# A change to a kernel

A Trainium2 kernel in Tile for eight cores. Each change is traced through the code before it is run; then its result is given, and at the end why.

## The inputs

From the reference program:

~~~python
kernel_name = 'mk_xattn_seq_d1_seqx_r4_669047'
~~~

The reference program's inputs, by name, type and shape, before any split over the cores:

~~~text
x: bfloat16 [32, 256, 320]
ctx_2048: bfloat16 [32, 120, 512]
fside_S_0: bfloat16 [256]
L0_xattn_W_q: bfloat16 [320, 320]
L0_xattn_W_k: bfloat16 [512, 320]
L0_xattn_W_v: bfloat16 [512, 320]
L0_xattn_W_k_ip: bfloat16 [512, 320]
L0_xattn_W_v_ip: bfloat16 [512, 320]
L0_xattn_W_out: bfloat16 [320, 320]
L0_xattn_b_out: bfloat16 [320]
~~~

## The kernel

This version passes the check below.

~~~python
import numpy as np
import concourse.bass as bass
from concourse import mybir
from concourse.kernels.custom_comms.operand import get_peer_info
from concourse.libnrt import PhysicalAddress, logical_to_physical_core_id
AF = mybir.ActivationFunctionType
ALU = mybir.AluOpType
AX = mybir.AxisListType
BF = mybir.dt.bfloat16
F32 = mybir.dt.float32
NB, S, C, T, TX, E, H = 4, 256, 320, 120, 116, 512, 20
def input_shard_spec():
    c = ("core_a", "core_b", "hbm")
    return {"x": (c, None, None), "ctx_2048": (c, None, None)}
def _const_tables():
    p = np.arange(128)
    tab = np.zeros((128, 34), np.float32)
    for hl in range(8):
        tab[:, hl * 4 : 4 + hl * 4] = (p // 16 == hl)[:, None]
    tab[:, 32] = (p % 32) < 16
    tab[:, 33] = (p % 32) >= 16
    return tab
def kernel(tc, ins, outs):
    nc = tc.nc
    x, ctx, fs = ins["x"], ins["ctx_2048"], ins["fside_S_0"]
    wq, wk, wv = ins["L0_xattn_W_q"], ins["L0_xattn_W_k"], ins["L0_xattn_W_v"]
    wki, wvi = ins["L0_xattn_W_k_ip"], ins["L0_xattn_W_v_ip"]
    wo, bo = ins["L0_xattn_W_out"], ins["L0_xattn_b_out"]
    out = outs[0]
    tab_d = nc.inline_tensor(_const_tables(), name="tab")
    ET = mybir.EngineType
    LO, HI = float(2.0**-60), float(2.0**60)
    LAST = NB - 1
    with (
        tc.sbuf_pool(name="const", bufs=1) as cp,
        tc.sbuf_pool(name="pp", bufs=10) as ppool,
        tc.sbuf_pool(name="small", bufs=2) as sm,
        tc.psum_pool(name="psS", bufs=2) as psS,
        tc.psum_pool(name="psU", bufs=2) as psU,
        tc.psum_pool(name="psW", bufs=2) as psW,
    ):
        tab = cp.tile([128, 34], F32, name="tabs")
        hm = tab[:, 0:32]
        idn = cp.tile([128, 128], BF, name="idn")
        ones = cp.tile([128, 128], BF, name="ones")
        xs = cp.tile([128, 8, 384], BF, name="xs")
        ctxs = cp.tile([128, NB, E], BF, name="ctxs")
        Wq = cp.tile([128, 3, 384], BF, name="Wq")
        Wk = cp.tile([128, 4, 384], BF, name="Wk")
        Wv = cp.tile([128, 4, C], BF, name="Wv")
        Wki = cp.tile([128, 4, 384], BF, name="Wki")
        Wvi = cp.tile([128, 4, 384], BF, name="Wvi")
        Wo = cp.tile([128, 3, C], BF, name="Wo")
        Wpc = cp.tile([128, NB, C], BF, name="Wpc")
        bob = cp.tile([128, C], BF, name="bob")
        msk = cp.tile([128, 2], BF, name="msk")
        mh = cp.tile([128, 1], F32, name="mh")
        msk32 = cp.tile([128, 2], F32, name="msk32")
        xT = cp.tile([128, NB, 3, S], BF, name="xT")
        qT = cp.tile([128, NB, 3, S], BF, name="qT")
        ctxT = cp.tile([128, NB, 4, T], BF, name="ctxT")
        kE = cp.tile([128, NB, 3, TX], BF, name="kE")
        kO = cp.tile([128, NB, 3, TX], BF, name="kO")
        G = cp.tile([128, NB, T], BF, name="G")
        V = cp.tile([128, NB, H, 21], BF, name="V")
        rnip = cp.tile([128, 16], F32, name="rnip")
        ipx = cp.tile([16, E], BF, name="ipx")
        ipT = cp.tile([128, 4, 16], BF, name="ipT")
        kipb = cp.tile([128, 3, NB, 32], BF, name="kipb")
        vipb = cp.tile([128, 3, NB, 80], BF, name="vipb")
        aip = cp.tile([128, NB, 2, 80], F32, name="aip")
        comb = [cp.tile([128, 2, 512], BF, name=f"comb{i}") for i in range(2)]
        res = cp.tile([128, 8, C], BF, name="res")
        gath = cp.tile([128, NB, 7, 2 * C], BF, name="gath")
        rmx = cp.tile([128, 2, 2, H], F32, name="rmx")
        rmn = cp.tile([128, 2, 2, H], F32, name="rmn")
        good = cp.tile([128, 4 * H], BF, name="good")
        goodb = cp.tile([128, 4 * H], BF, name="goodb")
        flag = cp.tile([1, 1], F32, name="flag")
        flags = cp.tile([1, 8], F32, name="flags")
        fsum = cp.tile([1, 1], F32, name="fsum")
        fint = cp.tile([1, 1], mybir.dt.int32, name="fint")
        xsf = xs[:].rearrange("p q c -> p (q c)")[:, 0 : 8 * C]
        res2 = xsf.rearrange("p (q c) -> p q c", c=C)
        gath2 = cp.tile([128, 7, 8 * C], BF, name="gath2")
        def kview(w):
            return w[:, :].rearrange("(k p) c -> p k c", p=128)
        def load_x(b, eng):
            eng.dma_start(
                out=xs[:, 2 * b : 2 * b + 2, 0:C],
                in_=x[b].rearrange("(st p) c -> p st c", p=128),
            )
        nc.scalar.dma_start(out=ctxs[0:T, 0, :], in_=ctx[0])
        load_x(0, nc.sync)
        nc.scalar.dma_start(out=Wk[:, :, 0:C], in_=kview(wk))
        nc.sync.dma_start(out=Wq[:, 0:2, 0:C], in_=kview(wq[0:256, :]))
        nc.sync.dma_start(out=Wq[0:64, 2, 0:C], in_=wq[256:320, :])
        nc.sync.dma_start(out=tab[:], in_=tab_d[:, :])
        nc.scalar.preload_act_table_set("natural_log_exp_and_others")
        warm = cp.tile([128, 512], BF, name="warm")
        nc.vector.memset(warm[:], 0.0)
        nc.gpsimd.memset(idn[:], 0.0)
        nc.gpsimd.affine_select(
            out=idn[:],
            in_=idn[:],
            compare_op=ALU.not_equal,
            fill=1.0,
            base=0,
            pattern=[[-1, 128]],
            channel_multiplier=1,
        )
        nc.vector.memset(xs[:, 0:2, C:384], 0.0)
        nc.vector.memset(Wk[:, :, C:384], 0.0)
        nc.gpsimd.memset(Wq[:, :, C:384], 0.0)
        nc.gpsimd.memset(Wq[64:128, 2, :], 0.0)
        nc.gpsimd.memset(xs[:, 2:8, C:384], 0.0)
        nc.sync.dma_start(out=ctxs[0:T, 1, :], in_=ctx[1])
        load_x(1, nc.sync)
        for b in range(NB):
            nc.sync.dma_start(out=ipx[4 * b : 4 * b + 4, :], in_=ctx[b, TX:T, :])
        nc.sync.dma_start(out=Wki[:, :, 0:C], in_=kview(wki))
        nc.sync.dma_start(out=Wvi[:, :, 0:C], in_=kview(wvi))
        nc.sync.dma_start(out=Wv[:], in_=kview(wv))
        nc.sync.dma_start(out=Wo[:, 0:2, :], in_=kview(wo[0:256, :]))
        nc.sync.dma_start(out=Wo[0:64, 2, :], in_=wo[256:320, :])
        nc.sync.dma_start(out=msk[:], in_=fs[:].rearrange("(st p) -> p st", p=128))
        for b in range(NB):
            nc.sync.dma_start(out=Wpc[80:81, b, :], in_=bo[:].unsqueeze(0))
        for b in (2, 3):
            nc.sync.dma_start(out=ctxs[0:T, b, :], in_=ctx[b])
            load_x(b, nc.sync)
        nc.gpsimd.memset(ones[:], 1.0)
        nc.gpsimd.memset(mh[:], -0.5)
        nc.gpsimd.memset(Wki[:, :, C:384], 0.0)
        nc.gpsimd.memset(Wvi[:, :, C:384], 0.0)
        nc.gpsimd.memset(rmx[:], 1.0)
        nc.gpsimd.memset(rmn[:], 1.0)
        nc.gpsimd.memset(vipb[:], 0.0)
        nc.gpsimd.memset(V[:, :, :, 16:17], 1.0)
        for cb in comb:
            nc.gpsimd.memset(cb[:, :, 320:384], 0.0)
            nc.gpsimd.memset(cb[:, :, 465:512], 0.0)
            nc.gpsimd.memset(cb[:, :, 464:465], 1.0)
        nc.gpsimd.tensor_copy(msk32[:], msk[:])
        def wtile(shape, dt, name):
            return psW.tile(shape, dt, name=name, tag="W")
        def utile(shape, dt, name):
            return psU.tile(shape, dt, name=name, tag="U")
        def prep_ctxT(b):
            ct = wtile([128, 4, 128], BF, "ct")
            for k in range(4):
                nc.tensor.transpose(
                    ct[:, k, 0:T], ctxs[0:T, b, k * 128 : (k + 1) * 128], idn[0:T, 0:T]
                )
            yield
            nc.scalar.copy(ctxT[:, b, :, :], ct[:, :, 0:T])
        def prep_xT(b):
            xt = wtile([128, 3, S], BF, "xt")
            for k in range(3):
                for st in range(2):
                    nc.tensor.transpose(
                        xt[:, k, st * 128 : (st + 1) * 128],
                        xs[:, 2 * b + st, k * 128 : (k + 1) * 128],
                        idn[:],
                    )
            yield
            nc.vector.tensor_copy(xT[:, b, :, :], xt[:])
        def prep_q(b, js, eng="act"):
            qp = wtile([128, 2, S], F32, "qp")
            for i, j in enumerate(js):
                for k in range(3):
                    nc.tensor.matmul(
                        qp[:, i, :],
                        lhsT=Wq[:, k, j * 128 : (j + 1) * 128],
                        rhs=xT[:, b, k, :],
                        start=k == 0,
                        stop=k == 2,
                    )
            yield
            dst = qT[:, b, js[0] : js[-1] + 1, :]
            if eng == "act":
                nc.scalar.mul(dst, qp[:, 0 : len(js), :], 0.25)
            else:
                nc.vector.tensor_scalar(dst, qp[:, 0 : len(js), :], 0.25, None, op0=ALU.mult)
        def prep_kG(b, js=(0, 1, 2), withG=True, split=False):
            kp = wtile([128, 4, 128], F32, "kp")
            n = len(js)
            for i, j in enumerate(js):
                for k in range(4):
                    nc.tensor.matmul(
                        kp[:, i, 0:T],
                        lhsT=Wk[:, k, j * 128 : (j + 1) * 128],
                        rhs=ctxT[:, b, k, :],
                        start=k == 0,
                        stop=k == 3,
                    )
            if withG:
                for k in range(4):
                    nc.tensor.matmul(
                        kp[0:T, 3, 0:T],
                        lhsT=ctxT[:, b, k, :],
                        rhs=ctxT[:, b, k, :],
                        start=k == 0,
                        stop=k == 3,
                    )
            yield
            sj = slice(js[0], js[-1] + 1)
            nc.scalar.mul(kE[:, b, sj, :], kp[:, 0:n, 0:TX], tab[:, 32:33])
            if split:
                nc.vector.tensor_scalar(
                    kO[:, b, sj, :], kp[:, 0:n, 0:TX], tab[:, 33:34], None, op0=ALU.mult
                )
            else:
                nc.scalar.mul(kO[:, b, sj, :], kp[:, 0:n, 0:TX], tab[:, 33:34])
            if withG:
                nc.scalar.copy(G[0:TX, b, :], kp[0:TX, 3, 0:T])
        def prep_vc(b):
            nc.gpsimd.tensor_tensor(
                V[0:TX, b, :, 17:21],
                G[0:TX, b, TX:T].unsqueeze(1).to_broadcast([TX, H, 4]),
                rnip[0:TX, 4 * b : 4 * b + 4].unsqueeze(1).to_broadcast([TX, H, 4]),
                op=ALU.mult,
            )
            yield
        def prep_v(b):
            vp = wtile([128, 512], F32, "vp")
            for k in range(4):
                nc.tensor.matmul(
                    vp[0:TX, 0:C],
                    lhsT=ctxT[:, b, k, 0:TX],
                    rhs=Wv[:, k, :],
                    start=k == 0,
                    stop=k == 3,
                )
            yield
            nc.scalar.copy(
                V[0:TX, b, :, 0:16], vp[0:TX, 0:C].rearrange("p (h d) -> p h d", d=16)
            )
        def prep_rnip():
            junk = sm.tile([16, E], BF, name="junk", bufs=1)
            n2 = sm.tile([16, 1], F32, name="n2", bufs=1)
            nc.scalar.activation(junk[:], ipx[:], AF.Square, accum_out=n2[:])
            rn = sm.tile([16, 1], F32, name="rn", bufs=1)
            nc.vector.tensor_scalar(n2[:], n2[:], 1e-24, None, op0=ALU.max)
            nc.gpsimd.tensor_tensor(rn[:], n2[:], mh[0:16], op=ALU.pow)
            dg = sm.tile([16, 16], F32, name="dg", bufs=1)
            nc.vector.tensor_scalar(
                dg[:], idn[0:16, 0:16], rn[:, 0:1], 0.5, op0=ALU.mult, op1=ALU.mult
            )
            on32 = sm.tile([16, 128], F32, name="on32", bufs=1)
            nc.gpsimd.memset(on32[:], 1.0)
            yield
            rp = wtile([128, 512], F32, "rp")
            nc.tensor.matmul(rp[:, 0:16], lhsT=on32[:], rhs=dg[:], start=True, stop=True)
            yield
            nc.vector.tensor_copy(rnip[:], rp[:, 0:16])
        def prep_ipT():
            it = wtile([128, 4, 16], BF, "it")
            for k in range(4):
                nc.tensor.transpose(
                    it[:, k, :], ipx[:, k * 128 : (k + 1) * 128], idn[0:16, 0:16]
                )
            yield
            nc.vector.tensor_copy(ipT[:], it[:])
        def prep_ip(which):
            W = (Wki, Wvi)[which]
            ip = wtile([128, 512], F32, "ip")
            for j in range(3):
                for k in range(4):
                    nc.tensor.matmul(
                        ip[:, j * 16 : (j + 1) * 16],
                        lhsT=W[:, k, j * 128 : (j + 1) * 128],
                        rhs=ipT[:, k, :],
                        start=k == 0,
                        stop=k == 3,
                    )
            yield
            for j in range(3):
                nh = 8 if j < 2 else 4
                dst = (
                    kipb[:, j, :, 0 : 4 * nh]
                    if which == 0
                    else vipb[:, j, :, 32 * j : 32 * j + 4 * nh]
                )
                nc.vector.tensor_tensor(
                    dst.rearrange("p b (h n) -> p b h n", n=4),
                    ip[:, j * 16 : (j + 1) * 16]
                    .rearrange("p (b n) -> p b n", n=4)
                    .unsqueeze(2)
                    .to_broadcast([128, NB, nh, 4]),
                    hm[:, 0 : 4 * nh]
                    .rearrange("p (h n) -> p h n", n=4)
                    .unsqueeze(1)
                    .to_broadcast([128, NB, nh, 4]),
                    op=ALU.mult,
                )
        def prep_wa(b):
            wp = wtile([128, 512], F32, "wp")
            for j in range(3):
                kk = 128 if j < 2 else 64
                nc.tensor.matmul(
                    wp[0:80, 0:C],
                    lhsT=vipb[0:kk, j, b, :],
                    rhs=Wo[0:kk, j, :],
                    start=j == 0,
                    stop=j == 2,
                )
            for st in range(2):
                for j in range(3):
                    n = 32 if j < 2 else 16
                    o = C + st * 80 + j * 32
                    nc.tensor.matmul(
                        wp[:, o : o + n],
                        lhsT=qT[:, b, j, st * 128 : (st + 1) * 128],
                        rhs=kipb[:, j, b, 0:n],
                        start=True,
                        stop=True,
                    )
            yield
            nc.scalar.copy(Wpc[0:80, b, :], wp[0:80, 0:C])
            nc.scalar.copy(
                aip[:, b, :, :], wp[:, C : C + 160].rearrange("p (s f) -> p s f", s=2)
            )
        def heat(n, mk=None):
            hp = (mk or utile)([128, 512], F32, "hp")
            for _ in range(n):
                nc.tensor.matmul(
                    hp[:], lhsT=warm[:, 0:128], rhs=warm[:], start=True, stop=True
                )
        Pa, Wa, Pt, St, Sp = {}, {}, {}, {}, {}
        def unit_heads(b, u):
            if b < LAST or u == 2:
                u = 4 if b == LAST else u
                return [
                    (4 * u + h, st, (slice(None), h, slice(st * 128, st * 128 + 128)))
                    for h in range(4)
                    for st in range(2)
                ]
            st, r0 = u // 3, 2 * ((u % 3) % 2)
            return [
                (2 * (4 * jj + r0 + i) + pr, st, (slice(None), 2 * i + jj, slice(pr * 128, pr * 128 + 128)))
                for i in range(2)
                for jj in range(2)
                for pr in range(2)
            ]
        def unit_S(b, u):
            sp = psS.tile([128, 2, 2, S], F32, name="sp", tag="S")
            if b < LAST or u == 2:
                uu = 4 if b == LAST else u
                for pr in range(2):
                    for i in range(2):
                        slot = 2 * uu + i
                        j, rg = slot // 4, 32 * (slot % 4)
                        nc.tensor.matmul(
                            sp[0:TX, i, pr, :],
                            lhsT=(kE, kO)[pr][rg : rg + 32, b, j, :],
                            rhs=qT[rg : rg + 32, b, j, :],
                            start=True,
                            stop=True,
                        )
            else:
                st, r0 = u // 3, 2 * ((u % 3) % 2)
                for jj in range(2):
                    for pr in range(2):
                        for i in range(2):
                            rg = 32 * (r0 + i)
                            nc.tensor.matmul(
                                sp[0:TX, i, jj, pr * 128 : pr * 128 + 128],
                                lhsT=(kE, kO)[pr][rg : rg + 32, b, jj, :],
                                rhs=qT[rg : rg + 32, b, jj, st * 128 : st * 128 + 128],
                                start=True,
                                stop=True,
                            )
            Sp[b, u] = sp
        def unit_exp(b, u):
            P = ppool.tile([128, 4, S], BF, name="P")
            po = P[0:TX]
            if b < LAST or u == 2:
                po = po.rearrange("p (i r) s -> p i r s", r=2)
            else:
                po = po.rearrange("p (i r) s -> p i r s", i=2)
            nc.scalar.activation(po, Sp[b, u][0:TX], AF.Exp)
            Pt[b, u] = P
            for h, st, ix in unit_heads(b, u):
                Pa[b, h, st] = P[(slice(0, TX),) + ix[1:]]
        def unit_U(b, u, heads=None):
            P = Pt[b, u]
            W = ppool.tile([128, 4, S], BF, name="W", bufs=9)
            for i in range(2):
                up = psU.tile([128, 2, S], F32, name="up", tag="U")
                nc.tensor.matmul(
                    up[0:TX],
                    lhsT=G[0:TX, b, 0:TX],
                    rhs=P[0:TX, 2 * i : 2 * i + 2, :],
                    start=True,
                    stop=True,
                )
                nc.vector.tensor_tensor(
                    W[0:TX, 2 * i : 2 * i + 2, :],
                    up[0:TX],
                    P[0:TX, 2 * i : 2 * i + 2, :],
                    op=ALU.mult,
                )
            for h, st, ix in heads or unit_heads(b, u):
                Wa[b, h, st] = W[(slice(0, TX),) + ix[1:]]
        def new_stats(b):
            for nm, sh in (("lu", [128, 2, 2, H]), ("rq", [128, 2, H]),
                           ("g", [128, 2, H, 4]), ("gm", [128, 2, H]), ("es", [128, 2, H])):
                St[b, nm] = sm.tile(sh, F32, name=nm)
        def pv_mm(b, pv, st, hs, off=0):
            for h in hs:
                o = h * 22 + off
                nc.tensor.matmul(
                    pv[:, o : o + 21],
                    lhsT=Pa[b, h, st],
                    rhs=V[0:TX, b, h, :],
                    start=True,
                    stop=True,
                )
                nc.tensor.matmul(
                    pv[:, o + 21 : o + 22],
                    lhsT=Wa[b, h, st],
                    rhs=ones[0:TX, 0:1],
                    start=True,
                    stop=True,
                )
        def norms(b, pvv, ss, pool, later=False):
            lu, rq = St[b, "lu"], St[b, "rq"]
            rl, qm = lu[:, 0, ss, :], lu[:, 1, ss, :]
            rq = rq[:, ss, :]
            nc.vector.tensor_scalar(qm, pvv[:, :, :, 21], 1e-38, None, op0=ALU.max)
            if pool:
                nc.gpsimd.tensor_tensor(
                    rq, qm, mh[:].unsqueeze(2).to_broadcast([128, ss.stop - ss.start, H]), op=ALU.pow
                )
            else:
                nc.scalar.activation(rq, qm, AF.Ln)
                nc.scalar.activation(rq, rq, AF.Exp, scale=-0.5)
            nc.vector.reciprocal(rl, pvv[:, :, :, 16])
            def fin():
                nc.vector.scalar_tensor_tensor(
                    rq, in0=rl, scalar=1e12, in1=rq, op0=ALU.mult, op1=ALU.min
                )
            if later:
                return fin
            fin()
        def fin_pv(b, st):
            if st == 0:
                new_stats(b)
                St[b, "pvs"] = sm.tile([128, 2, 440], F32, name="pvs")
            pv = wtile([128, 512], F32, "pv")
            pv_mm(b, pv, st, range(H))
            yield
            nc.scalar.copy(St[b, "pvs"][:, st, :], pv[:, 0:440])
        def fin_pvc(b, h0, h1, sts=(0, 1)):
            if h0 == 0:
                new_stats(b)
                St[b, "pvs"] = sm.tile([128, 2, 440], F32, name="pvs")
            nh = h1 - h0
            pv = wtile([128, 512], F32, "pv")
            for i, st in enumerate(sts):
                pv_mm(b, pv, st, range(h0, h1), (i * nh - h0) * 22)
            yield
            ss = slice(sts[0], sts[-1] + 1)
            nc.scalar.copy(
                St[b, "pvs"][:, ss, h0 * 22 : h1 * 22],
                pv[:, 0 : len(sts) * nh * 22].rearrange("p (s f) -> p s f", s=len(sts)),
            )
        def fin_st1(b, pool=False):
            norms(b, St[b, "pvs"][:].rearrange("p s (h e) -> p s h e", e=22), slice(0, 2), pool)
            if b != LAST - 1:
                check_acc(b)
            yield
        def fin_st2(b, eng):
            lu, rq, g = (St[b, nm] for nm in ("lu", "rq", "g"))
            pvv = St[b, "pvs"][:].rearrange("p s (h e) -> p s h e", e=22)
            eng.tensor_tensor(
                g[:], pvv[:, :, :, 17:21], rq[:].unsqueeze(3).to_broadcast([128, 2, H, 4]), op=ALU.mult
            )
            gf = g[:].rearrange("p s h n -> p s (h n)")
            eng.tensor_tensor(gf, gf, aip[:, b, :, :], op=ALU.add)
            rl = lu[:, 0]
            if b == LAST - 1:
                yield
                rl2 = sm.tile([128, 2, H], F32, name="rl2", bufs=1)
                nc.scalar.copy(rl2[:], rl)
                rl = rl2
            for st in range(2):
                nc.gpsimd.tensor_tensor(
                    comb[b % 2][:, st, 0:C].rearrange("p (h d) -> p h d", d=16),
                    pvv[:, st, :, 0:16],
                    rl[:, st, :].unsqueeze(2).to_broadcast([128, H, 16]),
                    op=ALU.mult,
                )
            yield
        def fin_ch1b(b, eng):
            g, gm = St[b, "g"], St[b, "gm"]
            nc.vector.tensor_reduce(gm[:], g[:], axis=AX.X, op=ALU.max)
            eng.tensor_tensor(
                g[:], g[:], gm[:].unsqueeze(3).to_broadcast([128, 2, H, 4]), op=ALU.subtract
            )
            yield
        def check_acc(b):
            lu = St[b, "lu"]
            nc.vector.tensor_tensor(rmx[:], rmx[:], lu[:], op=ALU.max)
            nc.vector.tensor_tensor(rmn[:], rmn[:], lu[:], op=ALU.min)
        def fin_ch1(b, eng, ss=slice(0, 2)):
            g, gm = St[b, "g"][:, ss], St[b, "gm"][:, ss]
            gf = g.rearrange("p s h n -> p s (h n)")
            eng.tensor_tensor(gf, gf, aip[:, b, ss, :], op=ALU.add)
            yield
            nc.vector.tensor_reduce(gm, g, axis=AX.X, op=ALU.max)
            eng.tensor_tensor(
                g, g, gm.unsqueeze(3).to_broadcast([128, ss.stop - ss.start, H, 4]), op=ALU.subtract
            )
        def fin_ch2(b, eng, ss=slice(0, 2), mid=None):
            n = ss.stop - ss.start
            g, es = St[b, "g"][:, ss], St[b, "es"][:, ss]
            nc.scalar.activation(g, g, AF.Exp)
            nc.vector.tensor_reduce(es, g, axis=AX.X, op=ALU.add)
            nc.vector.reciprocal(es, es)
            if mid:
                mid()
            if eng is nc.vector and n == 1:
                nc.vector.scalar_tensor_tensor(
                    comb[b % 2][:, ss, 384:464].rearrange("p s (h n) -> p s h n", n=4),
                    in0=es.unsqueeze(3).to_broadcast([128, n, H, 4]),
                    scalar=msk32[:, ss],
                    in1=g,
                    op0=ALU.mult,
                    op1=ALU.mult,
                )
                return
            eng.tensor_tensor(
                es, es, msk[:, ss].unsqueeze(2).to_broadcast([128, n, H]), op=ALU.mult
            )
            eng.tensor_tensor(
                comb[b % 2][:, ss, 384:464].rearrange("p s (h n) -> p s h n", n=4),
                g,
                es.unsqueeze(3).to_broadcast([128, n, H, 4]),
                op=ALU.mult,
            )
            yield
        def fin_tp(b, act=False):
            cb = comb[b % 2]
            tp = wtile([128, 2, 4, 128], BF, "tp")
            for st in range(2):
                for k in range(3):
                    nc.tensor.transpose(
                        tp[:, st, k, :], cb[:, st, k * 128 : (k + 1) * 128], idn[:]
                    )
                nc.tensor.transpose(tp[:, st, 3, :], cb[:, st, 384:512], idn[:])
            yield
            ts = sm.tile([128, 2, 4, 128], BF, name="ts")
            (nc.scalar.copy if act else nc.vector.tensor_copy)(ts[:], tp[:])
            St[b, "tsA"] = ts[:, :, 0:3, :]
            St[b, "tsB"] = ts[:, :, 3, :]
        def fin_tph(b, st, act=False, mk=None, hot=0):
            cb = comb[b % 2]
            tp = (mk or wtile)([128, 4, 128], BF, "tph")
            for k in range(4):
                for _ in range(hot if k == 3 else 0):
                    nc.tensor.transpose(tp[:, 3, :], idn[:], idn[:])
                nc.tensor.transpose(tp[:, k, :], cb[:, st, k * 128 : (k + 1) * 128], idn[:])
            yield
            ts = sm.tile([128, 4, 128], BF, name="tsh")
            (nc.scalar.copy if act else nc.vector.tensor_copy)(ts[:], tp[:])
            St[b, "ts", st] = ts
        def fin_tpA(b, sts=(0, 1), act=False, mk=None):
            cb = comb[b % 2]
            tp = (mk or wtile)([128, 2, 3, 128], BF, "tpA")
            for st in sts:
                for k in range(3):
                    nc.tensor.transpose(
                        tp[:, st, k, :], cb[:, st, k * 128 : (k + 1) * 128], idn[:]
                    )
            yield
            if (b, "tsA") not in St or len(sts) == 2:
                St[b, "tsA"] = sm.tile([128, 2, 3, 128], BF, name="tsA", bufs=1)
            ts = St[b, "tsA"]
            ss = slice(sts[0], sts[-1] + 1)
            (nc.scalar.copy if act else nc.vector.tensor_copy)(ts[:, ss], tp[:, ss])
        def fin_tpB(b, sts=(0, 1), act=False, mk=None):
            cb = comb[b % 2]
            tp = (mk or wtile)([128, 2, 128], BF, "tpB")
            for st in sts:
                nc.tensor.transpose(tp[0:81, st, :], cb[:, st, 384:465], idn[:])
            yield
            if (b, "tsB") not in St or len(sts) == 2:
                St[b, "tsB"] = sm.tile([128, 2, 128], BF, name="tsB", bufs=1)
            ts = St[b, "tsB"]
            ss = slice(sts[0], sts[-1] + 1)
            (nc.scalar.copy if act else nc.vector.tensor_copy)(ts[0:81, ss], tp[0:81, ss])
        def fp_res(b, st, fp):
            for k in range(3):
                n = min(128, C - k * 128)
                nc.tensor.matmul(
                    fp[:, k * 128 : k * 128 + n],
                    lhsT=xT[:, b, k, st * 128 : (st + 1) * 128],
                    rhs=idn[:, 0:n],
                    start=k == 0,
                    stop=False,
                )
        def fp_text(b, st, fp, first=False):
            for k in range(3):
                kk = 128 if k < 2 else 64
                nc.tensor.matmul(
                    fp[:, 0:C],
                    lhsT=(
                        St[b, "ts", st][0:kk, k, :]
                        if (b, "ts", st) in St
                        else St[b, "tsA"][0:kk, st, k, :]
                    ),
                    rhs=Wo[0:kk, k, :],
                    start=first and k == 0,
                    stop=False,
                )
        def fp_ip(b, st, fp):
            nc.tensor.matmul(
                fp[:, 0:C],
                lhsT=(
                    St[b, "ts", st][0:81, 3, :]
                    if (b, "ts", st) in St
                    else St[b, "tsB"][0:81, st, :]
                ),
                rhs=Wpc[0:81, b, :],
                start=False,
                stop=True,
            )
        def fin_fp(b, st):
            fp = wtile([128, 512], F32, "fp")
            pool = b == 0
            if not pool:
                fp_res(b, st, fp)
            fp_text(b, st, fp, pool)
            fp_ip(b, st, fp)
            yield
            if pool:
                fpc = sm.tile([128, C], F32, name="fpc", bufs=1)
                nc.scalar.copy(fpc[:], fp[:, 0:C])
                nc.gpsimd.tensor_tensor(
                    res[:, 2 * b + st, :], fpc[:], xs[:, 2 * b + st, 0:C], op=ALU.add
                )
            else:
                nc.scalar.copy(res[:, 2 * b + st, :], fp[:, 0:C])
        def fin_fpx(b, st):
            fp = wtile([128, 512], F32, "fp")
            fp_res(b, st, fp)
            fp_text(b, st, fp)
            fp_ip(b, st, fp)
            yield
            nc.scalar.copy(res2[:, 2 * b + st, :], fp[:, 0:C])
        groups = [list(range(8))]
        def phys_of(arm, r):
            lg = arm.logical - arm.logical % 8 + r
            ph = logical_to_physical_core_id(lg, arm.node_id_4, trn_type="TRN2")
            return PhysicalAddress.from_phys(ph, node_id=arm.node_id_4)
        def exchange(cc, sem, slots, mine, store, first=None):
            for arm in tc.SwitchCoreId([ET.Pool, ET.SP], n=128):
                rank = arm.logical % 8
                root = phys_of(arm, 0)
                if rank == 0:
                    total = 0
                    for r in range(1, 8):
                        src = phys_of(arm, r)
                        total += bin(get_peer_info(src, root).peer_dma_mask).count("1")
                    if first:
                        first()
                    cc.wait_entry_barrier(synchronizes=[slots])
                    cc.wait_inc(sem, total, acquire=[slots])
                    store()
                else:
                    peer = get_peer_info(arm.pa, root)
                    cc.remote_dma(
                        slots[:, rank - 1, :],
                        mine,
                        remote_sem=sem,
                        pid=peer.peer_pid,
                        routing_id=peer.peer_routing_id,
                        dma_engine_mask=peer.peer_dma_mask,
                    )
        def send(cc, b, sts=(0, 1), sem=None):
            ss = slice(sts[0], sts[-1] + 1)
            cs = slice(sts[0] * C, (sts[-1] + 1) * C)
            mine = res[:, 2 * b + sts[0] : 2 * b + sts[-1] + 1, :]
            ob = out.rearrange("(r b) (st p) c -> b p r st c", b=NB, p=128)[b]
            def own():
                nc.sync.dma_start(out=ob[:, 0, ss], in_=mine)
            if b == LAST:
                nc.scalar.dma_start(out=ob[:, 0, ss], in_=mine)
            def store():
                if len(sts) == 1:
                    nc.sync.dma_start(out=ob[:, 1:8, sts[0], :], in_=gath[:, b, :, cs])
                else:
                    for r in range(1, 8):
                        nc.sync.dma_start(
                            out=ob[:, r, ss],
                            in_=gath[:, b, r - 1, cs].rearrange("p (st c) -> p st c", c=C),
                        )
            exchange(
                cc,
                cc.sems[b] if sem is None else cc.sems[sem],
                gath[:, b, :, cs],
                mine.rearrange("p s c -> p (s c)"),
                store,
                own if b < LAST else None,
            )
            yield
        def check_good():
            nc.vector.tensor_scalar(
                goodb[:], rmx[:].rearrange("p a s h -> p (a s h)"), HI, None, op0=ALU.is_le
            )
            nc.vector.scalar_tensor_tensor(
                good[:],
                in0=rmn[:].rearrange("p a s h -> p (a s h)"),
                scalar=LO,
                in1=goodb[:],
                op0=ALU.is_ge,
                op1=ALU.mult,
            )
        def check_mm():
            cq = wtile([128, 512], F32, "cq")
            nc.tensor.matmul(
                cq[0:1, 0 : 4 * H], lhsT=ones[:, 0:1], rhs=good[:], start=True, stop=True
            )
            St["cq"] = cq
        def check_send(cc):
            cq = St["cq"]
            nc.vector.tensor_reduce(flag[:], cq[0:1, 0 : 4 * H], axis=AX.X, op=ALU.add)
            cc.remote_dma_broadcast_einops(
                flags[:], flag[:], remote_sem=cc.sems[NB], repeat="R p f -> S p (R f)"
            )
        def check_recv(cc):
            cc.wait_inc(cc.sems[NB], 16, acquire=[flags[:]])
            nc.vector.tensor_reduce(fsum[:], flags[:], axis=AX.X, op=ALU.add)
            nc.vector.tensor_copy(fint[:], fsum[:])
        def run(t):
            for _ in t:
                pass
        def exact_P(b, u):
            P = ppool.tile([128, 4, S], BF, name="P")
            for st in range(2):
                sl = slice(st * 128, (st + 1) * 128)
                sp = psS.tile([128, 2, 512], F32, name="spx", tag="S")
                for i in range(2):
                    slot = 2 * u + i
                    j, rg = slot // 4, 32 * (slot % 4)
                    for pr in range(2):
                        nc.tensor.matmul(
                            sp[:, i, pr * TX : (pr + 1) * TX],
                            lhsT=qT[rg : rg + 32, b, j, sl],
                            rhs=(kE, kO)[pr][rg : rg + 32, b, j, :],
                            start=True,
                            stop=True,
                        )
                spv = sp[:, :, 0 : 2 * TX].rearrange("p i (r t) -> p i r t", t=TX)
                nm = sm.tile([128, 2, 2], F32, name="nm")
                nc.vector.tensor_reduce(nm[:], spv, axis=AX.X, op=ALU.max)
                nc.vector.tensor_scalar(nm[:], nm[:], -1.0, None, op0=ALU.mult)
                Px = sm.tile([128, 4, TX], BF, name="Px")
                for i in range(2):
                    for r in range(2):
                        nc.scalar.activation(
                            Px[:, 2 * i + r, :], spv[:, i, r, :], AF.Exp, bias=nm[:, i, r : r + 1]
                        )
                pt = wtile([128, 4, 128], BF, "pt")
                for h in range(4):
                    nc.tensor.transpose(pt[0:TX, h, :], Px[:, h, :], idn[:])
                nc.vector.tensor_copy(P[0:TX, :, sl], pt[0:TX])
            Pt[b, u] = P
            heads = [
                (4 * u + h, st, (slice(None), h, slice(st * 128, st * 128 + 128)))
                for h in range(4)
                for st in range(2)
            ]
            for h, st, ix in heads:
                Pa[b, h, st] = P[(slice(0, TX),) + ix[1:]]
            unit_U(b, u, heads)
        def exact_path(cc):
            for b in range(1, NB):
                for st in range(2):
                    St.pop((b, "ts", st), None)
            for b in range(NB):
                for u in range(5):
                    exact_P(b, u)
                for t in (
                    fin_pv(b, 0),
                    fin_pv(b, 1),
                    fin_st1(b, True),
                    fin_st2(b, nc.gpsimd),
                    fin_ch1b(b, nc.gpsimd),
                    fin_ch2(b, nc.gpsimd),
                    fin_tpA(b),
                    fin_tpB(b),
                    fin_fpx(b, 0),
                    fin_fpx(b, 1),
                ):
                    run(t)
            def store():
                ob = out.rearrange("(r b) (st p) c -> p r (b st) c", b=NB, p=128)
                nc.sync.dma_start(out=ob[:, 0], in_=res2)
                for r in range(1, 8):
                    nc.sync.dma_start(
                        out=ob[:, r],
                        in_=gath2[:, r - 1, :].rearrange("p (q c) -> p q c", c=C),
                    )
            exchange(
                cc,
                cc.sems[NB + 1],
                gath2[:],
                xsf,
                store,
            )
        ev, held = {}, []
        def add(t, *slots):
            for n, ph in slots:
                ev.setdefault((n, ph), []).append(t)
        def warmup(n):
            while len(held) >= 2:
                run(held.pop(0))
            heat(n, wtile)
        hot = {}
        def phase(n, ph):
            for t in ev.get((n, ph), []):
                if ph == "C":
                    if n in hot:
                        warmup(hot[n])
                    while len(held) >= 2:
                        run(held.pop(0))
                    held.append(t)
                next(t, None)
                if ph != "C" and t in held and t.gi_frame is None:
                    held.remove(t)
        def pe(t, n, *more):
            add(t, (n, "C"), (n + 1, "A"), *more)
        add(prep_rnip(), (1, "B"), (3, "C"), (4, "A"))
        pe(prep_v(0), 1)
        pe(prep_ipT(), 1)
        add(prep_vc(0), (4, "B"))
        for b in range(1, NB):
            n0 = 5 * (b - 1)
            pe(prep_ctxT(b), max(n0 - 1, 0))
            pe(prep_xT(b), n0)
            pe(prep_kG(b), n0 + 1)
            pe(prep_q(b, (0, 1)), n0 + 2)
            if b == 1:
                pe(prep_ip(0), 2)
                pe(prep_ip(1), 3)
            add(prep_vc(b), (n0 + 6, "B"))
            pe(prep_v(b), n0 + (4 if b == LAST else 3))
            pe(prep_q(b, (2,)), n0 + (3 if b == LAST else 4))
        for b, n in enumerate((4, 7, 11, 15)):
            pe(prep_wa(b), n)
        with tc.collective(
            replica_groups=groups, shared_outs=[gath[:], gath2[:], flags[:]], sems=NB + 5
        ) as cc:
            d0 = [None]
            def d0_steps():
                d0[0] = ops(s0, vw(St[LAST, "pvs"][:, 0, :]), nc.gpsimd, nc.vector)
                for names in ("qm rl", "ln rs mn g add cv max sub", "exp", "sum rec pip"):
                    d0[0](names)
                    yield
            def acc2():
                check_acc(LAST - 1)
                yield
            last = 5 * NB - 1
            for b, (p0, p1, q1, q2, q3, q4, q5, tp, f0, f1) in enumerate(
                (
                    (5, 6, (7, "B"), (8, "A"), (9, "B"), (9, "B"), (10, "B"), 12, 14, 15),
                    (8, 10, (11, "B"), (12, "A"), (13, "B"), (13, "B"), (14, "B"), 16, 17, 17),
                    (13, 15, (16, "B"), (16, "B"), (17, "B"), (18, "A"), None, 18, 19, 19),
                )
            ):
                fast = b == LAST - 1
                eng = nc.gpsimd
                pe(fin_pvc(b, 0, 10), p0)
                pe(fin_pvc(b, 10, 20), p1)
                add(fin_st1(b), q1)
                st2 = fin_st2(b, eng)
                add(st2, q2)
                if fast:
                    add(st2, q3)
                add(fin_ch1b(b, nc.vector if fast else eng), q3)
                add(fin_ch2(b, nc.gpsimd), q4 if fast else q5)
                if fast:
                    d0s = d0_steps()
                    add(pv30, (18, "A"))
                    add(d0s, (18, "A"))
                    add(acc2(), (18, "A"))
                if fast:
                    add(fp11, (18, "A"))
                    pe(fin_tph(b, 0, True, hot=5), tp)
                    pe(fin_tph(b, 1, True), tp)
                    pe(fin_fp(b, 0), f0)
                else:
                    if b == 1:
                        pe(fin_tph(b, 0, True), tp)
                        pe(fin_tph(b, 1), tp)
                    else:
                        pe(fin_tp(b), tp)
                    pe(fin_fp(b, 0), f0)
                    if b == 1:
                        pv30 = fin_pvc(LAST, 0, 20, (0,))
                        add(pv30, (17, "C"))
                    if b == 1:
                        fp11 = fin_fp(b, 1)
                        add(fp11, (f1, "C"))
                    else:
                        pe(fin_fp(b, 1), f1)
                    if b == 1:
                        add(send(cc, b, (0,)), (f1 + 1, "A"))
                        add(send(cc, b, (1,), NB + 4), (f1 + 1, "B"))
                    else:
                        add(send(cc, b), (f1 + 1, "B"))
            add(d0s, (last - 1, "B"), (last, "A"), (last, "B"))
            with tc.manual_schedule(engines={ET.PE, ET.Activation, ET.DVE}):
                U = [(n // 5, n % 5) for n in range(5 * NB)]
                heat(7)
                run(prep_ctxT(0))
                run(prep_xT(0))
                heat(1)
                run(prep_kG(0, (0,), True, True))
                run(prep_q(0, (0,), "dve"))
                heat(1)
                unit_S(*U[0])
                unit_S(*U[1])
                unit_exp(*U[0])
                run(prep_kG(0, (1, 2), False))
                run(prep_q(0, (1, 2), "dve"))
                s0, s1 = slice(0, 1), slice(1, 2)
                def uh(u, st):
                    return [h for h, t, _ in unit_heads(LAST, u) if t == st]
                def vw(pv):
                    return pv[:, 0:440].rearrange("p (s h e) -> p s h e", s=1, e=22)
                def bc(t, n):
                    return t.unsqueeze(3).to_broadcast([128, 1, H, n])
                def cbv(ss):
                    return comb[LAST % 2][:, ss, 0:C].rearrange("p s (h d) -> p s h d", d=16)
                def ops(ss, pvv, ve, ge):
                    st = ss.start
                    sd = St[LAST, "lu"], St[LAST, "rq"][:, ss, :], St[LAST, "g"][:, ss]
                    lu, rq, g = sd
                    rl, qm = lu[:, 0, ss, :], lu[:, 1, ss, :]
                    gm, es = St[LAST, "gm"][:, ss], St[LAST, "es"][:, ss]
                    gf = g.rearrange("p s h n -> p s (h n)")
                    o = {}
                    o["qm"] = lambda: nc.vector.tensor_scalar(
                        qm, pvv[:, :, :, 21], 1e-38, None, op0=ALU.max
                    )
                    o["ln"] = lambda: nc.scalar.activation(rq, qm, AF.Ln)
                    o["rs"] = lambda: nc.scalar.activation(rq, rq, AF.Exp, scale=-0.5)
                    o["rl"] = lambda: nc.vector.reciprocal(rl, pvv[:, :, :, 16])
                    o["mn"] = lambda: nc.vector.scalar_tensor_tensor(
                        rq, in0=rl, scalar=1e12, in1=rq, op0=ALU.mult, op1=ALU.min
                    )
                    o["cv"] = lambda: ve.tensor_tensor(
                        cbv(ss), pvv[:, :, :, 0:16], bc(rl, 16), op=ALU.mult
                    )
                    o["g"] = lambda: ge.tensor_tensor(g, pvv[:, :, :, 17:21], bc(rq, 4), op=ALU.mult)
                    o["add"] = lambda: ge.tensor_tensor(gf, gf, aip[:, LAST, ss, :], op=ALU.add)
                    o["max"] = lambda: nc.vector.tensor_reduce(gm, g, axis=AX.X, op=ALU.max)
                    o["sub"] = lambda: nc.vector.tensor_tensor(g, g, bc(gm, 4), op=ALU.subtract)
                    o["exp"] = lambda: nc.scalar.activation(g, g, AF.Exp)
                    o["sum"] = lambda: nc.vector.tensor_reduce(es, g, axis=AX.X, op=ALU.add)
                    o["rec"] = lambda: nc.vector.reciprocal(es, es)
                    o["pip"] = lambda: nc.vector.scalar_tensor_tensor(
                        comb[LAST % 2][:, ss, 384:464].rearrange("p s (h n) -> p s h n", n=4),
                        in0=bc(es, 4),
                        scalar=msk32[:, st : st + 1],
                        in1=g,
                        op0=ALU.mult,
                        op1=ALU.mult,
                    )
                    def go(names):
                        for nm in names.split():
                            o[nm]()
                    return go
                pv31 = None
                for n in range(5 * NB):
                    phase(n, "A")
                    if n + 1 < 5 * NB:
                        unit_exp(*U[n + 1])
                    unit_U(*U[n])
                    if n + 2 < 5 * NB:
                        unit_S(*U[n + 2])
                    phase(n, "B")
                    phase(n, "C")
                    if n == 5 * NB - 1:
                        pv31 = psS.tile([128, 2, 512], F32, name="pv31", tag="S")
                        for u in (2, 3):
                            pv_mm(LAST, pv31[:, 0, :], 1, uh(u, 1))
                d1 = ops(s1, vw(pv31[:, 0, :]), nc.vector, nc.vector)
                phase(5 * NB, "A")
                run(send(cc, LAST - 1, (0,)))
                pv_mm(LAST, pv31[:, 0, :], 1, uh(4, 1))
                fp31 = psS.tile([128, 2, 512], F32, name="fp31", tag="S")
                t0 = fin_tph(LAST, 0, True, utile)
                next(t0)
                fp21 = fin_fp(LAST - 1, 1)
                next(fp21)
                fp30 = wtile([128, 512], F32, "fp30")
                fp_res(LAST, 0, fp30)
                fp_res(LAST, 1, fp31[:, 0, :])
                d1("qm ln rs rl cv mn g add")
                run(t0)
                tA1 = fin_tpA(LAST, (1,), True, utile)
                next(tA1)
                run(fp21)
                run(send(cc, LAST - 1, (1,), NB + 3))
                run(tA1)
                fp_text(LAST, 0, fp30)
                fp_ip(LAST, 0, fp30)
                d1("max sub exp")
                nc.scalar.copy(res[:, 2 * LAST, :], fp30[:, 0:C])
                run(send(cc, LAST, (0,)))
                fp_text(LAST, 1, fp31[:, 0, :])
                check_acc(LAST)
                d1("sum rec pip")
                check_good()
                tB1 = fin_tpB(LAST, (1,), False, utile)
                next(tB1)
                check_mm()
                run(tB1)
                check_send(cc)
                fp_ip(LAST, 1, fp31[:, 0, :])
                nc.scalar.copy(res[:, 2 * LAST + 1, :], fp31[:, 0, 0:C])
                run(send(cc, LAST, (1,), NB + 2))
            check_recv(cc)
            v = nc.values_load(fint[0:1, 0:1])
            with tc.If(v < 8 * 128 * 4 * H):
                exact_path(cc)
~~~

## The check

Each version is built for the chip and then run in the instruction-level simulator with its race detector on. The run must end, and the outputs must be finite and agree with the reference within bounds. A version can fail by a data race, a semaphore race, a deadlock, NaN or inf, wrong values, a read of memory that it has not written, or a refusal by the build. The simulator fills memory that was never written with NaN and refuses most reads of bytes that still belong to an earlier tile. Tile gives a tile its slot at its first write; tiles of one tag take their slots in the order in which the code first writes them, while other ready work may be reordered; a deadlock over slots is found when the kernel is built.

## Change 1, to the kernel above

~~~diff
--- before.py
+++ after.py
@@ -480,11 +480,6 @@
             gf = g[:].rearrange("p s h n -> p s (h n)")
             eng.tensor_tensor(gf, gf, aip[:, b, :, :], op=ALU.add)
             rl = lu[:, 0]
-            if b == LAST - 1:
-                yield
-                rl2 = sm.tile([128, 2, H], F32, name="rl2", bufs=1)
-                nc.scalar.copy(rl2[:], rl)
-                rl = rl2
             for st in range(2):
                 nc.gpsimd.tensor_tensor(
                     comb[b % 2][:, st, 0:C].rearrange("p (h d) -> p h d", d=16),
@@ -878,11 +873,10 @@
                 add(fin_st1(b), q1)
                 st2 = fin_st2(b, eng)
                 add(st2, q2)
-                if fast:
-                    add(st2, q3)
                 add(fin_ch1b(b, nc.vector if fast else eng), q3)
                 add(fin_ch2(b, nc.gpsimd), q4 if fast else q5)
                 if fast:
+                    add(send(cc, 1, (1,), NB + 4), (18, "A"))
                     d0s = d0_steps()
                     add(pv30, (18, "A"))
                     add(d0s, (18, "A"))
@@ -909,11 +903,10 @@
                         pe(fin_fp(b, 1), f1)
                     if b == 1:
                         add(send(cc, b, (0,)), (f1 + 1, "A"))
-                        add(send(cc, b, (1,), NB + 4), (f1 + 1, "B"))
                     else:
                         add(send(cc, b), (f1 + 1, "B"))
             add(d0s, (last - 1, "B"), (last, "A"), (last, "B"))
-            with tc.manual_schedule(engines={ET.PE, ET.Activation, ET.DVE}):
+            with tc.manual_schedule(engines={ET.PE, ET.Activation, ET.DVE, ET.Pool}):
                 U = [(n // 5, n % 5) for n in range(5 * NB)]
                 heat(7)
                 run(prep_ctxT(0))
~~~

### Trace

1. Hunks in order.
 - `fin_st2`: for batch 2 the extra `yield` and the `rl2` copy (tag `rl2`, [128,2,H]) go. Pool now reads `rl = lu[:, 0]` directly.
 - `add(st2, q3)` goes, so batch 2's `fin_st2` is only stepped at (16,"B").
 - In the `fast` branch, `send(cc, 1, (1,), NB + 4)` is added at (18,"A").
 - The same send at (f1 + 1,"B") = (18,"B") goes. It touches `res[:, 3, :]`, `gath[:, 1, :, 320:640]`, semaphore NB+4 = 8, and rows of `out`.
 - `manual_schedule` also takes `ET.Pool`.

2. `fin_st2` without the pause. At (16,"B") the list runs `fin_st1(2)`, then `fin_st2(2)`. `norms` writes `lu` with `nc.vector.reciprocal(rl, ...)` before Pool reads it, and Tile orders the two engines. The generator now reaches its only `yield` after both `comb[0]` writes, so one step does all the work. `fin_ch1b` at (17,"B") finds `g` complete. Dropping `q3` loses nothing.

3. Does the longer read of `lu` clash with a reuse? `sm` has two buffers, and here batches 0 to 3 alternate: batch 2 has slot 0 and batch 3 has slot 1. `new_stats(3)` runs at (17,"C") in `pv30` and takes batch 1's slot. Batch 2's `lu` is not displaced. `acc2` at (18,"A") only reads it. This closes.

4. Pool in written order: can a rank-0 wait on Pool block its own producers? `cc.wait_inc(sem, total, acquire=[slots])` counts peers' remote DMAs. Peers reach their sends without data from the root; their branch only issues `cc.remote_dma`. Pool work written before the send is already ahead of it in the queue. No cycle appears in the printed lines, though how the entry barrier works inside is not printed.

5. The moved send: is `res[:, 3, :]` written before it? The writer is `fp11 = fin_fp(1, 1)`. After its yield, `pool` is false and it runs `nc.scalar.copy(res[:, 2 * b + st, :], fp[:, 0:C])`, row 2·1+1 = 3. It is added at (17,"C") and at (18,"A").

6. List order at (18,"A"). The batch 1 iteration adds `fin_fp(1,0)` (from `pe` at 17) and `send(cc, 1, (0,))`. The batch 2 iteration then adds the new `send(cc, 1, (1,), NB + 4)`, then `pv30`, `d0s`, `acc2()`, and only after these `fp11`. `phase` walks the list with `next(t, None)`, so the send's body is traced before the second step of `fp11`.

7. Could `held` finish `fp11` earlier? At (16,"C") the two `fin_tph(1, ·)` enter `held`; at (17,"A") both are exhausted and removed. At (17,"C"):
 - `fin_fp(1,0)` enters an empty list.
 - `pv30` makes two entries.
 - Before `fp11`, `while len(held) >= 2` runs `fin_fp(1,0)` to its end, which writes row 2.
 - `fp11` enters, leaving `[pv30, fp11]`.
 Nothing follows `fp11` at (17,"C"), and `hot` is empty. Between there and the send at trip 18 only `fin_fp(1,0)` (spent) and the row-2 send are stepped. So `fp11` has stopped at its yield, and row 3 has no write.

8. Does any other line write row 3? `res` is a `bufs=1` const tile with no memset. Rows 0 and 1 come from batch 0, and row 2 from `fin_fp(1,0)`. Tile takes dependencies in traced order, so the later copy to row 3 is ordered after the send's read; it cannot supply the data. The Trainium skill's rule that a DMA must wait for its producer has no producer to name here.

9. Who reads it? On rank 0, `own()` issues `nc.sync.dma_start(out=ob[:, 0, ss], in_=mine)`; on ranks 1 to 7, `cc.remote_dma(..., mine, ...)`. All 640 bytes per partition of row 3 (320 bf16) are unwritten, and `store()` would carry them on to `out`. In batch 0, `send(cc, 0)` at (16,"B") follows `fin_fp(0,1)` at (16,"A"), so it is sound.

10. Weighing. The read of row 3 before its only writer is certain on every schedule and on every core, because the traced order fixes it. The consequence would be NaN in the output, but the unwritten read comes first. It is not a race, since the later write is ordered behind the read. The Pool ordering is only a remote risk. Forecast: failure by a read of never-written memory, with NaN as the nearest alternative label.

Verdict before the run: it reads memory that it has not written, or goes out of bounds (chance of passing: 4 in 100).

### Result

The version read memory that it had not written, or went out of bounds.

~~~text
concourse.bass_interp.WorkerFailure: Worker process crashed during simulation: 2 (exit code 1)
Worker 2 raised RuntimeError: Attempt to read data for sbuf tensor res_143 (id: 36) accessed memory that's uninitialized
~~~

## Trying a fix

Step 6 found it: at (18,"A") the new `send(cc, 1, (1,), NB + 4)` is traced ahead of `fp11`, the only writer of `res[:, 3, :]`. The message's sbuf tensor `res_143` is that `res`; worker 2 likely stopped first by chance, since every core has the same list.

~~~diff
--- before.py
+++ after.py
@@ -877,5 +877,4 @@
                 add(fin_ch2(b, nc.gpsimd), q4 if fast else q5)
                 if fast:
-                    add(send(cc, 1, (1,), NB + 4), (18, "A"))
                     d0s = d0_steps()
                     add(pv30, (18, "A"))
@@ -884,4 +883,5 @@
                 if fast:
                     add(fp11, (18, "A"))
+                    add(send(cc, 1, (1,), NB + 4), (18, "A"))
                     pe(fin_tph(b, 0, True, hot=5), tp)
                     pe(fin_tph(b, 1, True), tp)
~~~

At (18,"A") `fp11` now takes its second step and copies into row 3 before the send is traced, so all 320 columns have a producer. The order of the sends, the semaphore 8 and the slots stay the same. Pool keeps its written order, and the first run got through the build with it. The remaining risk is a fault between Pool and the collective that the early stop hid; it looks small. Chance of passing: 90 in 100.

The patched version passed the check.

The run confirms that the missing order was the fault, though not on a chip, where it was not run. The patch cures it: the send's read now follows its producer. It keeps every part of the change and only gives up the place ahead of `pv30`, `d0s` and `acc2()` in the list. The old slot (18,"B") would also put the send after the write, but takes that line back; it was not run with the rest of the change. Pool in the manual schedule was not tested alone.

## Why change 1 failed

Tile builds dependencies from the traced order, and `phase` traces a slot's entries in the order in which `add` appended them; a read traced before its only write has no producer to wait for. Before the change, the send's place at `(f1 + 1, "B")`, after the whole of (18,"A"), protected the row.

A chip would be harmed too (not run): by the code's order, whatever those bytes held would go to `out` rows of batch 1.

The trace in hindsight. The trace reached the real cause. Steps 5 to 7 decided it, and the recount agrees with them on three points: the row is written only after `fp11`'s yield, the send comes first in the list, and `held` ends as `[pv30, fp11]`. Steps 6 and 7 miss one entry: `add(fin_ch2(b, nc.gpsimd), q4 if fast else q5)` puts batch 2's `fin_ch2` at (18,"A") just ahead of the moved send, so step 7's "only `fin_fp(1,0)` (spent) and the row-2 send are stepped" is false. `fin_ch2` neither writes `res` nor steps `fp11`, so the conclusion stands.

Step 4 is false: "can a rank-0 wait on Pool block its own producers?" treats `cc.wait_inc(sem, total, acquire=[slots])` as a Pool wait. By default it executes nothing and holds no engine; later accesses of `slots` wait for the count. Its conclusion, no cycle there, still stands, and the patched version, with Pool still in the manual schedule, supports it. That step also rested on the unprinted entry barrier.

Step 3 is wrong on timing where it says that `new_stats(3)` "takes batch 1's slot" at (17,"C"): a tile gets its slot at its first write, which for batch 3's `lu` is the `qm` step of `d0_steps` at (18,"A"). Its conclusion is unchanged. The pass settles the `rl2` removal in the simulator only.

To carry over. When a send or other reader is moved between slots of a generator schedule, list that slot's entries in the order they are added, and check that the producer's step past its `yield` comes before the reader. Tile orders by the traced order and cannot wait for a write that is traced later.
